# A change to a kernel

A Trainium2 kernel in raw Bass. Each change is traced through the code before it is run; then its result is given, and at the end why.

## The inputs

The reference program's inputs, by name, type and shape:

~~~text
x: float32 [6250, 512]
src: int32 [100000]
dst: int32 [100000]
L0_gnn_W_src: float32 [512, 512]
L0_gnn_b_src: float32 [512]
L0_gnn_W_dst: float32 [512, 512]
L0_gnn_b_dst: float32 [512]
L0_gnn_W_val: float32 [512, 512]
L0_gnn_b_val: float32 [512]
L0_gnn_attn_l: float32 [8, 64]
L0_gnn_attn_r: float32 [8, 64]
L0_ffn_Wr: float32 [512, 8]
L0_ffn_br: float32 [8]
L0_ffn_W1: float32 [8, 512, 256]
L0_ffn_b1: float32 [8, 256]
L0_ffn_W2: float32 [8, 256, 512]
L0_ffn_b2: float32 [8, 512]
~~~

## The kernel

This version passes the check below. Parts that the changes do not touch are left out, as marked.

~~~python
from contextlib import ExitStack
import concourse.bass as bass
from concourse import mybir
F32 = mybir.dt.float32
BF16 = mybir.dt.bfloat16
I32 = mybir.dt.int32
ALU = mybir.AluOpType
ACT = mybir.ActivationFunctionType
AX_X = mybir.AxisListType.X
RMAX = bass.bass_isa.ReduceOp.max
P = 128
N = 6250
E = 100000
D = 512
KC = D // P
H = 8
HD = D // H
NT = -(-N // P)
# ... lines 19 to 24 stand in the diff
Q = 8
WG = 4
# ... lines 27 to 29 left out
S = 4
SCH = 7
ROW = D + H
SUM = D + 3 * H
NX = 8
HID = 256
FT = NT + NX - 1
XROW = D + 2
NEG_SLOPE = 0.2
LN_EPS = 1e-5
BANK = 512
FAR = 1 << 20
assert STEPS == NWORD * WORD and NG == NPASS * Q and SCH * P >= STEPS + Q * G and EPAD >= E
class Chain:
    def __init__(self, eng, sem):
        self.eng, self.sem, self.n, self.made = eng, sem, 0, 0
    def __call__(self, ins):
        ins.then_inc(self.sem, 1)
        self.n, self.made = self.n + 1, self.made + 1
        self.eng.wait_ge(self.sem, self.n)
def wait(eng, sem, value):
    if not isinstance(value, int) or value > 0:
        eng.wait_ge(sem, value)
def looped(eng, chain, first, last, body):
    per, base, before = (chain.per, chain.n, chain.made) if chain else (0, 0, 0)
# ... lines 55 to 61 left out
def below(count):
    return lambda t: not isinstance(t, int) or t < count
def tiles(eng, chain, count, ring, step, straight=1):
    def one_pass(k):
        before = chain.made if chain else 0
        for r in range(ring):
            if not isinstance(k, int) or ring * k + r < count:
                step(ring * k + r, r, k)
        if chain and isinstance(k, int):
            chain.per = chain.made - before
    last = count // ring - 1
    for k in range(straight):
        one_pass(k)
    looped(eng, chain, straight, last, one_pass)
    for k in range(last, -(-count // ring)):
        one_pass(k)
def carry_wait(dve, c):
    dve.tensor_scalar(c.junk[:, 0:1], c.junk[:, 1:2], 1.0, None, ALU.mult)
def tensors(nc, ctx, tag):
    sb = lambda name, shape, dt=F32: ctx.enter_context(nc.sbuf_tensor(f"{tag}_{name}", shape, dt))
    ps = lambda name, shape, dt=F32: ctx.enter_context(nc.psum_tensor(f"{tag}_ps_{name}", shape, dt))
    sem = lambda name: ctx.enter_context(nc.semaphore(f"{tag}_{name}"))
    return sb, ps, sem
def constants(nc, c):
    with ExitStack() as ctx:
        _, _, sem = tensors(nc, ctx, "cst")
        made, ordered = sem("made"), sem("ordered")
        block = ctx.enter_context(nc.Block())
        @block.gpsimd
        def _(pool):
            pool.iota(c.lane_i[:, :], pattern=[[1, P]], base=0, channel_multiplier=0).then_inc(made, 1)
            pool.iota(c.part_i[:, :], pattern=[[0, 1]], base=0, channel_multiplier=1).then_inc(made, 1)
            pool.iota(c.step_i[:, :], pattern=[[P, SCH]], base=0, channel_multiplier=1).then_inc(made, 1)
            pool.iota(c.count_i[:, :], pattern=[[1, STEPS + 1]], base=0, channel_multiplier=0).then_inc(made, 1)
        @block.vector
        def _(dve):
            link = Chain(dve, ordered)
            dve.wait_ge(made, 4)
            dve.tensor_copy(c.step[:, :], c.step_i[:, :])
            dve.tensor_copy(c.count[:, :], c.count_i[:, :])
            dve.memset(c.ones[:, :], 1.0)
            dve.memset(c.zeros_bf[:, :], 0.0)
            dve.memset(c.junk[:, :], 0.0)
            dve.memset(c.eps[:, :], LN_EPS)
            link(dve.tensor_copy(c.lane[:, :], c.lane_i[:, :]))
# ... lines 107 to 121 stand in the diff
        std = sb("std", [P, 2, 1])
        rstd = sb("rstd", [P, 2, 1])
        xn = sb("xn", [P, 2, D])
        xT = sb("xT", [P, 2, D])
        row = sb("row", [P, 2, ROW])
# ... lines 127 to 133 stand in the diff
        transposed, copied, projected, row_ready = sem("transposed"), sem("copied"), sem("projected"), sem("row_ready")
        ordered = sem("ordered")
        exists = below(NT)
# ... lines 137 to 149 stand in the diff
                sp.dma_start(xt[0:n, r], x[bass.ds(i * P, n), :]).then_inc(x_in[r], 16)
            def store(i, s):
                sp.wait_ge(row_ready, i + 1)
                sp.dma_start(table[bass.ds(i * P, P), :], row[:, s]).then_inc(row_out[s], 16)
            def step(i, r, k):
                if exists(i + 3):
# ... lines 156 to 159 left out
            tiles(sp, None, NT, 4, step)
            sp.wait_ge(row_out[0], 16 * (NT // 2 + 1))
            sp.wait_ge(row_out[1], 16 * (NT // 2))
# ... lines 163 to 178 stand in the diff
                link(dve.bn_stats(stats[:, s], xt[:, r]))
                carry_wait(dve, c)
                dve.bn_aggr(mv[:, s], stats[:, s]).then_inc(moments, 1)
                dve.wait_ge(moments, i + 1)
                dve.wait_ge(std_ready, i + 1)
                link(dve.reciprocal(rstd[:, s], std[:, s]))
                wait(dve, transposed, i - 1)
                dve.tensor_scalar(xn[:, s], xt[:, r], mv[:, s, 0:1], rstd[:, s], ALU.subtract, ALU.mult).then_inc(xn_ready, 1)
            def evacuate(i, s, turn):
# ... lines 188 to 196 stand in the diff
                if exists(i + 2):
                    normalise(i + 2, (r + 2) % 4, k + (r + 2) // 4)
                evacuate(i, r % 2, 2 * k + r // 2)
            tiles(dve, link, NT, 4, step)
        @block.scalar
        def _(act):
            def root(i, s):
                act.wait_ge(moments, i + 1)
                act.activation(std[:, s], mv[:, s, 1:2], ACT.Sqrt, bias=c.eps[:, 0:1]).then_inc(std_ready, 1)
            def copy(i, s):
                act.wait_ge(transposed, i + 1)
                wait(act, projected, i - 1)
                act.copy(xT[:, s], ps_t[s][:, :]).then_inc(copied, 1)
            root(0, 0)
            copy(0, 0)
            root(1, 1)
            def step(i, r, k):
                if exists(i + 2):
                    root(i + 2, r % 2)
                if exists(i + 1):
                    copy(i + 1, (r + 1) % 2)
            tiles(act, None, NT, 4, step)
        @block.tensor
        def _(pe):
            def transpose(i, s):
                pe.wait_ge(xn_ready, i + 1)
                wait(pe, copied, i - 1)
                for k in range(KC):
                    ins = pe.transpose(ps_t[s][:, k * P:(k + 1) * P], xn[:, s, k * P:(k + 1) * P], c.ident[:, :])
                ins.then_inc(transposed, 1)
            def project(i, s):
# ... lines 228 to 256 stand in the diff
        tile_i = sb("tile_i", [P, SCH], I32)
        rows_i = sb("rows_i", [P, 2, SCH, P], I32)
        rows_f = sb("rows_f", [P, 2, SCH, P])
        passed = sb("passed", [NT, STEPS + 1])
        brow = sb("brow", [1, STEPS + 1])
# ... lines 262 to 272 stand in the diff
        ps_r = [ps(f"r{i}", [P, P]) for i in range(2)]
        pads_ready, padded, dst_in = sem("pads_ready"), sem("padded"), sem("dst_in")
        counted, summed, tiles_ready = sem("counted"), sem("summed"), sem("tiles_ready")
# ... lines 276 to 282 stand in the diff
            sp.dma_start(src_pad[0:E].rearrange("(a b) -> a b", b=800), src.rearrange("(a b) -> a b", b=800)).then_inc(padded, 16)
            sp.dma_start(dst_pad[0:E].rearrange("(a b) -> a b", b=800), dst.rearrange("(a b) -> a b", b=800)).then_inc(padded, 16)
            sp.wait_ge(pads_ready, 2)
# ... lines 286 to 299 stand in the diff
                    pool.indirect_dma_start(
                        out=rows_i[:, which, ch], out_offset=None, in_=pad_rows.rearrange("(t e) -> t e", e=P),
                        in_offset=bass.IndirectOffsetOnAxis(ap=tile_i[:, ch:ch + 1], axis=0)).then_inc(rows_in, 16)
            pool.wait_ge(rows_in, 16 * 2 * SCH)
# ... lines 304 to 329 stand in the diff
                                       accum_out=block_of[:, ch]))
            link(dve.tensor_tensor(tile_f[:, :], c.step[:, :], block_of[:, :, 0], ALU.subtract))
            link(dve.tensor_scalar(tile_f[:, :], tile_f[:, :], float(ET - 1), None, ALU.min))
            dve.tensor_copy(tile_i[:, :], tile_f[:, :]).then_inc(tiles_ready, 1)
            dve.tensor_scalar(passed[:, :], c.count[0:NT, :], lcol[:, 0:1], None, ALU.is_gt).then_inc(passed_ready, 1)
# ... lines 335 to 338 left out
            link(dve.tensor_tensor(flags, brow[:, 1:STEPS + 1], brow[:, 0:STEPS], ALU.subtract))
            link(dve.tensor_tensor(flag[:, :, :], flag[:, :, :], bits[:, :, :].broadcast_to([1, NWORD, WORD]), ALU.mult))
# ... lines 341 to 358 stand in the diff
            for ch in range(SCH):
                ins = dve.tensor_scalar(rows_f[:, 1, ch], rows_f[:, 1, ch], block_of[:, ch], None, ALU.subtract)
            link(ins)
            dve.engine_nop().then_inc(rows_ready, 1)
# ... lines 363 to 365 left out
                ch = n % SCH
                dve.tensor_copy(out[:, ch * P:(ch + 1) * P], ps_r[n % 2][:, :]).then_inc(kept, 1)
# ... lines 368 to 375 stand in the diff
                      start=True, stop=True).then_inc(brow_done, 1)
            pe.wait_ge(rows_ready, 1)
# ... lines 378 to 383 stand in the diff
        index = sb("index", [P, Q, G], I32)
        rows = sb("rows", [P, Q, G, ROW])
# ... lines 386 to 392 left out
        z2 = sb("z2", [P, S, G, H])
# ... lines 394 to 402 left out
        ps_den = ps("den", [P, 2 * BANK])
        indexed, gathered = sem("indexed"), [sem(f"gathered{q}") for q in range(Q)]
        hot_ready, hot_turned, hot_copied = sem("hot_ready"), sem("hot_turned"), sem("hot_copied")
        er_ready, logits_ready, weights_ready = sem("er_ready"), sem("logits_ready"), sem("weights_ready")
        messages_ready, summed = sem("messages_ready"), sem("summed")
# ... lines 408 to 410 left out
        ordered, filled = sem("ordered"), sem("filled")
        block = ctx.enter_context(nc.Block())
        @block.sync
        def _(sp):
            sp.sem_inc(out_free, 2)
            def store(b, s, turn):
                sp.wait_ge(block_read, b + 2)
                sp.dma_start(sums[bass.ds(b * P, P), :], out[:, s * SUM:(s + 1) * SUM]).then_inc(block_out[s], 16)
                sp.wait_ge(block_out[s], 16 * (turn + 1))
                sp.sem_inc(out_free, 1)
            with sp.Fori(0, NT // 2) as k:
                for s in range(2):
                    store(2 * k + s, s, k)
            store(NT - 1, 0, NT // 2)
        @block.gpsimd
        def _(pool):
            pool.memset(junk[:, :], 0.0).then_inc(filled, 1)
            pool.wait_ge(filled, 1)
            def gather(g, q):
                pool.wait_ge(indexed, g + 1)
                pool.tensor_tensor(junk[:, q:q + 1], junk[:, Q:Q + 1], junk[:, Q:Q + 1], ALU.add).then_inc(filled, 1)
                for j in range(G):
                    pool.indirect_dma_start(
                        out=rows[:, q, j], out_offset=None, in_=table,
                        in_offset=bass.IndirectOffsetOnAxis(ap=index[:, q, j:j + 1], axis=0)).then_inc(gathered[q], 16)
            def one_pass(k):
                for q in range(Q):
                    gather(Q * k + q, q)
            one_pass(0)
            looped(pool, None, 1, NPASS, one_pass)
            for g in range(NG, NG + 2):
                gather(g, g % Q)
        @block.vector
        def _(dve):
# ... lines 445 to 447 left out
            def hots(g, q):
                wait(dve, summed, g - Q + 1)
                for j in range(G):
                    ins = dve.tensor_scalar(hot16[:, q, j], lane16[:, :], c.step_dst[:, bass.ds(g * G + j, 1)], None, ALU.is_equal)
# ... lines 452 to 560 left out
        def _(pe):
# ... lines 562 to 567 left out
            def spread(g, b, e):
# ... lines 569 to 571 left out
                for j in range(G):
                    for part in range(3):
                        ins = pe.matmul(ps_er[e][:, j], hotT[:, b, j], stage[:, b, j, part], start=part == 0, stop=part == 2)
# ... lines 575 to 592 left out
            def accumulate(g, q):
# ... lines 594 to 597 left out
                with pe.If(((word >> (q % WG * G)) & (2 ** G - 1)) != 0):
                    for j in range(G):
                        with pe.If(((word >> (q % WG * G + j)) & 1) == 1):
# ... lines 601 to 605 left out
                            ins = open_block()
                            if j == G - 1:
                                ins.then_inc(summed, 1)
                        with pe.Else():
                            ins = step_products(q, j)
                            if j == G - 1:
                                ins.then_inc(summed, 1)
                with pe.Else():
                    for j in range(G):
                        ins = step_products(q, j)
                    ins.then_inc(summed, 1)
# ... lines 617 to 635 left out
def node_update_phase(nc, c, x, sums, x1_rows, Wr, br):
    with ExitStack() as ctx:
        sb, ps, sem = tensors(nc, ctx, "upd")
        wr = sb("wr", [P, KC, NX])
        brb = sb("brb", [P, NX])
        agg = sb("agg", [P, 4, SUM])
        xt = sb("xt", [P, 4, D])
# ... lines 643 to 649 stand in the diff
        xT = sb("xT", [P, 2, D])
        ps_t = [ps(f"t{i}", [P, D]) for i in range(2)]
        ps_r = [ps(f"r{i}", [P, NX]) for i in range(2)]
# ... lines 653 to 658 stand in the diff
        exists = below(NT)
        block = ctx.enter_context(nc.Block())
        @block.sync
        def _(sp):
            sp.dma_start(wr[:, :, :], Wr.rearrange("(k p) n -> p k n", p=P)).then_inc(weights_in, 16)
            sp.dma_start(brb[:, :], br.rearrange("(o n) -> o n", o=1).broadcast_to([P, NX])).then_inc(weights_in, 16)
            def load(i, r):
                wait(sp, added, i - 3)
                n = NLAST if isinstance(i, int) and i == NT - 1 else P
                sp.dma_start(agg[:, r], sums[bass.ds(i * P, P), :]).then_inc(tile_in[r], 16)
                sp.dma_start(xt[0:n, r], x[bass.ds(i * P, n), :]).then_inc(tile_in[r], 16)
            def store(i, s):
                sp.wait_ge(xn_ready, i + 1)
                sp.dma_start(x1_rows[bass.ds(i * P, P), :], row[:, s]).then_inc(row_out[s], 16)
            def step(i, r, k):
                if exists(i + 3):
# ... lines 675 to 677 left out
                load(i, i)
# ... lines 679 to 728 stand in the diff
                act.copy(xT[:, s], ps_t[s][:, :]).then_inc(copied, 1)
            root(0, 0)
            root(1, 1)
            copy(0, 0)
            def step(i, r, k):
                if exists(i + 2):
                    root(i + 2, r % 2)
                if exists(i + 1):
                    copy(i + 1, (r + 1) % 2)
            tiles(act, None, NT, 4, step)
        @block.tensor
        def _(pe):
            def transpose(i, s):
                pe.wait_ge(xn_ready, i + 1)
                wait(pe, copied, i - 1)
                for k in range(KC):
                    ins = pe.transpose(ps_t[s][:, k * P:(k + 1) * P], xn[:, s, k * P:(k + 1) * P], c.ident[:, :])
                ins.then_inc(transposed, 1)
            def route(i, s):
                pe.wait_ge(copied, i + 1)
                wait(pe, routes_read, i - 1)
                for k in range(KC):
                    ins = pe.matmul(ps_r[s][:, :], xT[:, s, k * P:(k + 1) * P], wr[:, k], start=k == 0, stop=k == KC - 1)
                ins.then_inc(routed, 1)
            pe.wait_ge(weights_in, 32)
            transpose(0, 0)
            def step(i, r, k):
                if exists(i + 1):
# ... lines 757 to 763 stand in the diff
        score = sb("score", [P, NT, NX])
# ... lines 765 to 769 left out
        tiles = sb("tiles", [P, NX])
        tiles_i = sb("tiles_i", [P, NX], I32)
# ... lines 772 to 786 left out
        ps_list = ps("list", [P, FT])
# ... lines 788 to 793 stand in the diff
        @block.vector
        def _(dve):
            link = Chain(dve, ordered)
            route = c.route[:, :].rearrange("p (t e) -> p t e", e=NX)
            dve.memset(zeros[:, :], 0.0)
            dve.tensor_scalar(beyond[:, :], c.part[:, :], float(NLAST), None, ALU.is_ge)
            link(dve.tensor_scalar(rank8[:, :], c.lane[:, 0:NX], -1.0, float(NX), ALU.mult, ALU.add))
            link(dve.tensor_reduce(best[:, :], route, AX_X, ALU.max))
# ... lines 802 to 807 left out
            dve.engine_nop().then_inc(chosen_ready, 1)
# ... lines 809 to 833 left out
            for t in range(NT):
                wait(dve, listed, t - 1)
# ... lines 836 to 846 left out
            link(dve.scalar_tensor_tensor(listed_f[:, 1], ps_list[:, :], -1.0, listed_f[:, 0], ALU.add, ALU.add))
            link(dve.tensor_copy(c.nodes[:, :], listed_f[:, 1]))
        @block.tensor
        def _(pe):
            pe.wait_ge(chosen_ready, 1)
            flat = chosen[:, :, :].rearrange("p t e -> p (t e)")
            pe.matmul(ps_in[:, :], c.upper[:, :], flat, start=True, stop=True)
            pe.matmul(ps_tot[:, :], c.ones[:, :], flat, start=True, stop=True).then_inc(counted, 1)
# ... lines 855 to 869 stand in the diff
        h = sb("h", [P, 2, HID])
        hT = sb("hT", [P, 2, HID])
        yo = sb("yo", [P, 2, D])
        ps_x = [ps(f"x{i}", [P, D]) for i in range(2)]
# ... lines 874 to 893 stand in the diff
                if t >= R:
                    pool.wait_ge(y_ready, t - R + 1)
                pool.indirect_dma_start(out=rows[:, t % R], out_offset=None, in_=x1_rows,
                                        in_offset=bass.IndirectOffsetOnAxis(ap=c.nodes[:, t:t + 1], axis=0)).then_inc(gathered[t % R], 16)
# ... lines 898 to 909 left out
        def _(dve):
            link = Chain(dve, ordered)
            def normalise(t, r, turn):
                dve.wait_ge(gathered[r], 16 * (turn + 1))
                wait(dve, x_turned, t - 1)
                dve.tensor_scalar(xn[:, r % 2], rows[:, r, 0:D], rows[:, r, D:D + 1], rows[:, r, D + 1:XROW],
                                  ALU.subtract, ALU.mult).then_inc(xn_ready, 1)
# ... lines 917 to 932 stand in the diff
            ahead = {}
            def step(t, r, k):
                if exists(t + 3):
# ... lines 936 to 947 left out
        def _(act):
            def copy(t, s):
                act.wait_ge(x_turned, t + 1)
                wait(act, h_done, t - 1)
                act.copy(xT[:, s], ps_x[s][:, :]).then_inc(xT_ready, 1)
            def relu(t, s):
                act.wait_ge(h_turned, t + 1)
                wait(act, y_done, t - 1)
                act.activation(hT[:, s], ps_t[:, s], ACT.Relu).then_inc(hT_ready, 1)
            copy(0, 0)
            copy(1, 1)
            def step(t, r, k):
                relu(t, r % 2)
                if exists(t + 2):
                    copy(t + 2, r % 2)
            tiles(act, None, FT, R, step)
        @block.tensor
        def _(pe):
            def turn_x(t, s):
                pe.wait_ge(xn_ready, t + 1)
                wait(pe, xT_ready, t - 1)
                for k in range(KC):
                    ins = pe.transpose(ps_x[s][:, k * P:(k + 1) * P], xn[:, s, k * P:(k + 1) * P], c.ident[:, :])
                ins.then_inc(x_turned, 1)
            def first(t, s, e):
# ... lines 973 to 979 stand in the diff
                pe.wait_ge(h_ready, t + 1)
                wait(pe, hT_ready, t - 1)
                for k in range(HC):
                    ins = pe.transpose(ps_t[:, s, k * P:(k + 1) * P], h[:, s, k * P:(k + 1) * P], c.ident[:, :])
                ins.then_inc(h_turned, 1)
            def second(t, s, e):
# ... lines 986 to 997 stand in the diff
            ahead = {}
            def step(t, r, k):
                turn_h(t, r % 2)
                if exists(t + 2):
# ... lines 1002 to 1012 left out
class Shared:
    def __init__(self, nc, ctx):
        sb = lambda name, shape, dt=F32: ctx.enter_context(nc.sbuf_tensor(name, shape, dt))
# ... lines 1016 to 1020 left out
        self.part = sb("part", [P, 1])
        self.step = sb("step", [P, SCH])
        self.count = sb("count", [P, STEPS + 1])
        self.ones = sb("ones", [P, P])
        self.zeros_bf = sb("zeros_bf", [P, D], BF16)
        self.junk = sb("junk", [1, 2])
        self.eps = sb("eps", [P, 1])
        self.ident = sb("ident", [P, P])
        self.upper = sb("upper", [P, P])
        self.logit = sb("logit", [P, NT * 2 * H])
        self.logit3 = sb("logit3", [P, (NT + 1) * 3 * 2 * H], BF16)
        self.step_src = sb("step_src", [P, SCH * P], I32)
        self.step_dst = sb("step_dst", [P, SCH * P])
        self.control = sb("control", [1, NWORD + 2], I32)
# ... lines 1035 to 1040 stand in the diff
    dst_pad = nc.dram_tensor("dst_pad", (EPAD,), I32).ap()
    sums = nc.dram_tensor("sums", (NT * P, SUM), F32).ap()
    x1_rows = nc.dram_tensor("x1_rows", (NT * P, XROW), F32).ap()
# ... lines 1044 to 1055 stand in the diff
    import numpy as np
    import concourse.bacc as bacc
# ... lines 1058 to 1067 left out
~~~

## The check

Each version is built for the chip and then run in the instruction-level simulator with its race detector on. The run must end, and the outputs must be finite and agree with the reference within bounds. A version can fail by a data race, a semaphore race, a deadlock, NaN or inf, wrong values, a read of memory that it has not written, or a refusal by the build. The simulator fills memory that was never written with NaN and refuses most reads of bytes that still belong to an earlier tile.

## Change 1, to the kernel above

~~~diff
--- before.py
+++ after.py
@@ -19,6 +19,7 @@
 NLAST = N - (NT - 1) * P
 ET = 784
 EPAD = ET * P
+FC = 7
 STEPS = ET + NT - 1
 G = 4
 NG = STEPS // G
@@ -107,15 +108,9 @@
             link(dve.tensor_copy(c.part[:, :], c.part_i[:, :]))
             dve.tensor_scalar(c.ident[:, :], c.lane[:, :], c.part[:, 0:1], None, ALU.is_equal)
             dve.tensor_scalar(c.upper[:, :], c.lane[:, :], c.part[:, 0:1], None, ALU.is_gt)
-def node_phase(nc, c, x, W_src, b_src, W_dst, b_dst, W_val, b_val, attn_l, attn_r, table):
+def node_phase(nc, c, w, x, table):
     with ExitStack() as ctx:
         sb, ps, sem = tensors(nc, ctx, "nod")
-        wval = sb("wval", [P, KC, D])
-        wlog = sb("wlog", [P, 2, KC, D])
-        attn = sb("attn", [P, 2, D])
-        bias = sb("bias", [P, 3, D])
-        wel = sb("wel", [P, KC, 2, H])
-        bel = sb("bel", [P, 2, H])
         xt = sb("xt", [P, 4, D])
         stats = sb("stats", [P, 2, 6])
         mv = sb("mv", [P, 2, 2])
@@ -127,7 +122,6 @@
         ps_t = [ps(f"t{i}", [P, D]) for i in range(2)]
         ps_v = [ps(f"v{i}", [P, D]) for i in range(2)]
         ps_e = [ps(f"e{i}", [P, 2 * H]) for i in range(2)]
-        weights_in, weights_ready = sem("weights_in"), sem("weights_ready")
         x_in = [sem(f"x_in{i}") for i in range(4)]
         row_out = [sem(f"row_out{i}") for i in range(2)]
         moments, std_ready, xn_ready = sem("moments"), sem("std_ready"), sem("xn_ready")
@@ -137,13 +131,6 @@
         block = ctx.enter_context(nc.Block())
         @block.sync
         def _(sp):
-            sp.dma_start(wval[:, :, :], W_val.rearrange("(k p) n -> p k n", p=P)).then_inc(weights_in, 16)
-            sp.dma_start(wlog[:, 0], W_src.rearrange("(k p) n -> p k n", p=P)).then_inc(weights_in, 16)
-            sp.dma_start(wlog[:, 1], W_dst.rearrange("(k p) n -> p k n", p=P)).then_inc(weights_in, 16)
-            for i, a in enumerate((attn_l, attn_r)):
-                sp.dma_start(attn[:, i], a.rearrange("(o h) f -> o (h f)", o=1).broadcast_to([P, D])).then_inc(weights_in, 16)
-            for i, b in enumerate((b_val, b_src, b_dst)):
-                sp.dma_start(bias[:, i], b.rearrange("(o n) -> o n", o=1).broadcast_to([P, D])).then_inc(weights_in, 16)
             def load(i, r):
                 wait(sp, xn_ready, i - 3)
                 n = NLAST if isinstance(i, int) and i == NT - 1 else P
@@ -163,16 +150,6 @@
         @block.vector
         def _(dve):
             link = Chain(dve, ordered)
-            dve.wait_ge(weights_in, 16 * 8)
-            for i in range(2):
-                for k in range(KC):
-                    link(dve.tensor_tensor(wlog[:, i, k], wlog[:, i, k], attn[:, i], ALU.mult))
-                link(dve.tensor_tensor(bias[:, 1 + i], bias[:, 1 + i], attn[:, i], ALU.mult))
-                for k in range(KC):
-                    link(dve.tensor_reduce(wel[:, k, i], wlog[:, i, k].rearrange("p (h f) -> p h f", h=H), AX_X, ALU.add))
-                ins = dve.tensor_reduce(bel[:, i], bias[:, 1 + i].rearrange("p (h f) -> p h f", h=H), AX_X, ALU.add)
-                link(ins)
-            dve.engine_nop().then_inc(weights_ready, 1)
             def normalise(i, r, turn):
                 s = r % 2
                 dve.wait_ge(x_in[r], 16 * (turn + 1))
@@ -188,9 +165,9 @@
                 dve.wait_ge(projected, i + 1)
                 wait(dve, row_out[s], 16 * turn)
                 link(dve.tensor_tensor(c.logit[:, bass.ds(i * 2 * H, 2 * H)], ps_e[s][:, :],
-                                       bel[:, :, :].rearrange("p a h -> p (a h)"), ALU.add))
+                                       w.bel[:, :, :].rearrange("p a h -> p (a h)"), ALU.add))
                 dve.tensor_scalar(row[:, s, D:ROW], c.logit[:, bass.ds(i * 2 * H, H)], 1.0, None, ALU.mult)
-                dve.tensor_tensor(row[:, s, 0:D], ps_v[s][:, :], bias[:, 0], ALU.add).then_inc(row_ready, 1)
+                dve.tensor_tensor(row[:, s, 0:D], ps_v[s][:, :], w.bias[:, 0], ALU.add).then_inc(row_ready, 1)
             normalise(0, 0, 0)
             normalise(1, 1, 0)
             def step(i, r, k):
@@ -228,29 +205,27 @@
                 pe.wait_ge(copied, i + 1)
                 wait(pe, row_ready, i - 1)
                 for k in range(KC):
-                    pe.matmul(ps_v[s][:, :], xT[:, s, k * P:(k + 1) * P], wval[:, k], start=k == 0, stop=k == KC - 1)
+                    pe.matmul(ps_v[s][:, :], xT[:, s, k * P:(k + 1) * P], w.wval[:, k], start=k == 0, stop=k == KC - 1)
                 for k in range(KC):
                     ins = pe.matmul(ps_e[s][:, :], xT[:, s, k * P:(k + 1) * P],
-                                    wel[:, k].rearrange("p a h -> p (a h)"), start=k == 0, stop=k == KC - 1)
+                                    w.wel[:, k].rearrange("p a h -> p (a h)"), start=k == 0, stop=k == KC - 1)
                 ins.then_inc(projected, 1)
-            pe.wait_ge(weights_ready, 1)
             transpose(0, 0)
             def step(i, r, k):
                 if exists(i + 1):
                     transpose(i + 1, (r + 1) % 2)
                 project(i, r % 2)
             tiles(pe, None, NT, 4, step)
-def edge_phase(nc, c, src, dst, src_pad, dst_pad):
+def edge_phase(nc, c, w, src, dst, W_src, b_src, W_dst, b_dst, W_val, b_val, attn_l, attn_r, src_pad, dst_pad):
     with ExitStack() as ctx:
         sb, ps, sem = tensors(nc, ctx, "edg")
         pad = sb("pad", [1, 2, EPAD - E], I32)
-        dst_i = sb("dst_i", [P, ET], I32)
-        dst_f = sb("dst_f", [P, ET])
-        below = sb("below", [P, NT, 1])
-        scratch = sb("scratch", [P, ET])
-        last_i = sb("last_i", [P, NT], I32)
+        dst_i = sb("dst_i", [ET // FC, FC, P], I32)
+        firsts = sb("firsts", [ET // FC, FC])
+        ends = sb("ends", [P, NT])
+        starts = sb("starts", [ET // FC, FC, NT])
+        scratch = sb("scratch", [P, NT])
         last = sb("last", [P, NT])
-        lcol_i = sb("lcol_i", [NT, 1], I32)
         lcol = sb("lcol", [NT, 1])
         block_of = sb("block_of", [P, SCH, 1])
         tile_f = sb("tile_f", [P, SCH])
@@ -262,11 +237,6 @@
         bits = sb("bits", [1, 1, WORD])
         flag = sb("flag", [1, NWORD, WORD])
         word = sb("word", [1, NWORD])
-        top = sb("top", [P, 2, H])
-        gtop = sb("gtop", [P, 2, H])
-        z = sb("z", [P, NT, H])
-        z2 = sb("z2", [P, NT, H])
-        rest = sb("rest", [P, NT * 2 * H])
         ps_c = ps("c", [P, NT])
         ps_l = ps("l", [NT, 1])
         ps_b = ps("b", [1, 2, 512])
@@ -276,7 +246,7 @@
         rows_in, rows_ready = sem("rows_in"), sem("rows_ready")
         passed_ready, brow_done = sem("passed_ready"), sem("brow_done")
         turned, kept, ordered = sem("turned"), sem("kept"), sem("ordered")
-        tops_ready, tops_all = sem("tops_ready"), sem("tops_all")
+        weights_in = sem("weights_in")
         block = ctx.enter_context(nc.Block())
         @block.sync
         def _(sp):
@@ -286,14 +256,18 @@
             sp.dma_start(src_pad[E:EPAD].rearrange("(o n) -> o n", o=1), pad[:, 0]).then_inc(padded, 16)
             sp.dma_start(dst_pad[E:EPAD].rearrange("(o n) -> o n", o=1), pad[:, 1]).then_inc(padded, 16)
             sp.wait_ge(padded, 64)
-            sp.dma_start(dst_i[:, :], dst_pad.rearrange("(p n) -> p n", p=P)).then_inc(dst_in, 16)
+            sp.dma_start(dst_i[:, :, :], dst_pad.rearrange("(p j e) -> p j e", j=FC, e=P)).then_inc(dst_in, 16)
+            sp.dma_start(w.wval[:, :, :], W_val.rearrange("(k p) n -> p k n", p=P)).then_inc(weights_in, 16)
+            sp.dma_start(w.wlog[:, 0], W_src.rearrange("(k p) n -> p k n", p=P)).then_inc(weights_in, 16)
+            sp.dma_start(w.wlog[:, 1], W_dst.rearrange("(k p) n -> p k n", p=P)).then_inc(weights_in, 16)
+            for i, a in enumerate((attn_l, attn_r)):
+                sp.dma_start(w.attn[:, i], a.rearrange("(o h) f -> o (h f)", o=1).broadcast_to([P, D])).then_inc(weights_in, 16)
+            for i, b in enumerate((b_val, b_src, b_dst)):
+                sp.dma_start(w.bias[:, i], b.rearrange("(o n) -> o n", o=1).broadcast_to([P, D])).then_inc(weights_in, 16)
         @block.gpsimd
         def _(pool):
             pool.memset(pad[:, 0], 0).then_inc(pads_ready, 1)
             pool.memset(pad[:, 1], FAR).then_inc(pads_ready, 1)
-            pool.wait_ge(tops_ready, 2)
-            pool.partition_all_reduce(gtop[:, :, :].rearrange("p a h -> p (a h)"),
-                                      top[:, :, :].rearrange("p a h -> p (a h)"), P, RMAX).then_inc(tops_all, 1)
             pool.wait_ge(tiles_ready, 1)
             for which, pad_rows in enumerate((src_pad, dst_pad)):
                 for ch in range(SCH):
@@ -304,26 +278,19 @@
         @block.vector
         def _(dve):
             link = Chain(dve, ordered)
-            el = c.logit[:, :].rearrange("p (t a h) -> p t a h", a=2, h=H)
-            link(dve.tensor_reduce(top[:, 0], el[:, :, 0].rearrange("p t h -> p h t"), AX_X, ALU.max))
-            link(dve.tensor_scalar(z[:, :, :], el[:, :, 0], -1.0, None, ALU.mult))
-            dve.tensor_reduce(top[:, 1], z[:, :, :].rearrange("p t h -> p h t"), AX_X, ALU.max).then_inc(tops_ready, 2)
-            dve.wait_ge(tops_ready, 2)
+            link(dve.tensor_scalar(ends[:, :], c.count[:, 0:NT], float(P), float(P), ALU.mult, ALU.add))
+            link(dve.memset(ends[:, NT - 1:NT], float(2 * FAR)))
             for j in range(WORD):
                 dve.memset(bits[:, :, j:j + 1], float(1 << j))
             dve.wait_ge(dst_in, 16)
-            link(dve.tensor_copy(dst_f[:, :], dst_i[:, :]))
-            for b in range(NT):
-                end = float(P * (b + 1)) if b < NT - 1 else float(2 * FAR)
-                link(dve.tensor_scalar(scratch[:, :], dst_f[:, :], end, 0.0, ALU.is_lt, ALU.add, accum_out=below[:, b]))
+            link(dve.tensor_copy(firsts[:, :], dst_i[:, :, 0]))
+            for j in range(FC):
+                ins = dve.tensor_scalar(starts[:, j], ends[0:ET // FC, :], firsts[:, j:j + 1], None, ALU.is_gt)
+            link(ins)
             dve.engine_nop().then_inc(counted, 1)
             dve.wait_ge(summed, 1)
-            for n, ints, out, add in ((ps_c[:, :], last_i[:, :], last[:, :], c.count[:, 0:NT]),
-                                      (ps_l[:, :], lcol_i[:, :], lcol[:, :], c.part[0:NT, 0:1])):
+            for n, out, add in ((ps_c[:, :], last[:, :], c.count[:, 0:NT]), (ps_l[:, :], lcol[:, :], c.part[0:NT, 0:1])):
                 link(dve.tensor_scalar(out, n, -1.0, 0.0, ALU.add, ALU.max))
-                link(dve.tensor_copy(ints, out))
-                link(dve.tensor_scalar(ints, ints, 7, None, ALU.arith_shift_right))
-                link(dve.tensor_copy(out, ints))
                 link(dve.tensor_tensor(out, out, add, ALU.add))
             for ch in range(SCH):
                 link(dve.tensor_scalar(scratch[:, 0:NT], last[:, :], c.step[:, ch:ch + 1], 0.0, ALU.is_lt, ALU.add,
@@ -341,18 +308,17 @@
             link(dve.tensor_reduce(word[:, :], flag[:, :, :], AX_X, ALU.add))
             dve.memset(c.control[:, NWORD:], 0)
             link(dve.tensor_copy(c.control[:, 0:NWORD], word[:, :]))
-            dve.wait_ge(tops_all, 1)
-            shift = el[:, :, 0]
-            link(dve.tensor_tensor(z[:, :, :], el[:, :, 1], gtop[:, 0:1].broadcast_to([P, NT, H]), ALU.add))
-            link(dve.scalar_tensor_tensor(shift, z[:, :, :], NEG_SLOPE, z[:, :, :], ALU.mult, ALU.max))
-            link(dve.tensor_copy(rest[:, :], c.logit[:, :]))
-            rests = rest[:, :].rearrange("p (t l) -> p t l", t=NT)
-            parts = c.logit3[:, 0:NT * 6 * H].rearrange("p (t a l) -> p t a l", t=NT, a=3)
-            dve.memset(c.logit3[:, NT * 6 * H:], 0.0)
-            for part in range(3):
-                link(dve.tensor_copy(parts[:, :, part], rests))
-                if part < 2:
-                    link(dve.tensor_tensor(rests, rests, parts[:, :, part], ALU.subtract))
+            dve.wait_ge(weights_in, 16 * 7)
+            for i in range(2):
+                for k in range(KC):
+                    dve.tensor_tensor(w.wlog[:, i, k], w.wlog[:, i, k], w.attn[:, i], ALU.mult)
+                ins = dve.tensor_tensor(w.bias[:, 1 + i], w.bias[:, 1 + i], w.attn[:, i], ALU.mult)
+            link(ins)
+            for i in range(2):
+                for k in range(KC):
+                    dve.tensor_reduce(w.wel[:, k, i], w.wlog[:, i, k].rearrange("p (h f) -> p h f", h=H), AX_X, ALU.add)
+                ins = dve.tensor_reduce(w.bel[:, i], w.bias[:, 1 + i].rearrange("p (h f) -> p h f", h=H), AX_X, ALU.add)
+            link(ins)
             dve.wait_ge(rows_in, 16 * 2 * SCH)
             link(dve.tensor_copy(rows_f[:, :, :, :], rows_i[:, :, :, :]))
             link(dve.tensor_scalar(block_of[:, :, :], block_of[:, :, :], float(P), None, ALU.mult))
@@ -368,8 +334,11 @@
         @block.tensor
         def _(pe):
             pe.wait_ge(counted, 1)
-            pe.matmul(ps_c[:, :], c.ones[:, :], below[:, :, 0], start=True, stop=True)
-            pe.matmul(ps_l[:, :], below[:, :, 0], c.ones[:, 0:1], start=True, stop=True).then_inc(summed, 1)
+            for j in range(FC):
+                pe.matmul(ps_c[:, :], c.ones[0:ET // FC, :], starts[:, j], start=j == 0, stop=j == FC - 1)
+            for j in range(FC):
+                ins = pe.matmul(ps_l[:, :], starts[:, j], c.ones[0:ET // FC, 0:1], start=j == 0, stop=j == FC - 1)
+            ins.then_inc(summed, 1)
             pe.wait_ge(passed_ready, 1)
             pe.matmul(ps_b[:, 0, :], c.ones[0:NT, 0:1], passed[:, 0:512], start=True, stop=True)
             pe.matmul(ps_b[:, 1, 0:STEPS + 1 - 512], c.ones[0:NT, 0:1], passed[:, 512:STEPS + 1],
@@ -378,6 +347,36 @@
             for n in range(2 * SCH):
                 wait(pe, kept, n - 1)
                 pe.transpose(ps_r[n % 2][:, :], rows_f[:, n // SCH, n % SCH], c.ident[:, :]).then_inc(turned, 1)
+def shift_phase(nc, c):
+    with ExitStack() as ctx:
+        sb, _, sem = tensors(nc, ctx, "shi")
+        top = sb("top", [P, H])
+        gtop = sb("gtop", [P, H])
+        z = sb("z", [P, NT, H])
+        rest = sb("rest", [P, NT * 2 * H])
+        top_ready, top_all, ordered = sem("top_ready"), sem("top_all"), sem("ordered")
+        block = ctx.enter_context(nc.Block())
+        @block.gpsimd
+        def _(pool):
+            pool.wait_ge(top_ready, 1)
+            pool.partition_all_reduce(gtop[:, :], top[:, :], P, RMAX).then_inc(top_all, 1)
+        @block.vector
+        def _(dve):
+            link = Chain(dve, ordered)
+            el = c.logit[:, :].rearrange("p (t a h) -> p t a h", a=2, h=H)
+            dve.tensor_reduce(top[:, :], el[:, :, 0].rearrange("p t h -> p h t"), AX_X, ALU.max).then_inc(top_ready, 1)
+            dve.wait_ge(top_all, 1)
+            shift = el[:, :, 0]
+            link(dve.tensor_tensor(z[:, :, :], el[:, :, 1], gtop[:, :].unsqueeze(1).broadcast_to([P, NT, H]), ALU.add))
+            link(dve.scalar_tensor_tensor(shift, z[:, :, :], NEG_SLOPE, z[:, :, :], ALU.mult, ALU.max))
+            link(dve.tensor_copy(rest[:, :], c.logit[:, :]))
+            rests = rest[:, :].rearrange("p (t l) -> p t l", t=NT)
+            parts = c.logit3[:, 0:NT * 6 * H].rearrange("p (t a l) -> p t a l", t=NT, a=3)
+            dve.memset(c.logit3[:, NT * 6 * H:], 0.0)
+            for part in range(3):
+                link(dve.tensor_copy(parts[:, :, part], rests))
+                if part < 2:
+                    link(dve.tensor_tensor(rests, rests, parts[:, :, part], ALU.subtract))
 def message_phase(nc, c, table, sums):
     with ExitStack() as ctx:
         sb, ps, sem = tensors(nc, ctx, "msg")
@@ -643,7 +642,6 @@
         den = sb("den", [P, 2, H])
         rst = sb("rst", [P, 2, D])
         stats = sb("stats", [P, 2, 6])
-        mv = sb("mv", [P, 2, 2])
         std = sb("std", [P, 2, 1])
         row = sb("row", [P, 2, XROW])
         xn = sb("xn", [P, 2, D])
@@ -653,6 +651,7 @@
         weights_in = sem("weights_in")
         tile_in = [sem(f"tile_in{i}") for i in range(4)]
         row_out = [sem(f"row_out{i}") for i in range(2)]
+        den_ready, averaged = sem("den_ready"), sem("averaged")
         added, moments, std_ready, xn_ready = sem("added"), sem("moments"), sem("std_ready"), sem("xn_ready")
         transposed, copied, routed, routes_read, ordered = (sem("transposed"), sem("copied"), sem("routed"),
                                                             sem("routes_read"), sem("ordered"))
@@ -679,50 +678,64 @@
             tiles(sp, None, NT, 4, step)
             sp.wait_ge(row_out[0], 16 * (NT // 2 + 1))
             sp.wait_ge(row_out[1], 16 * (NT // 2))
+        @block.gpsimd
+        def _(pool):
+            def average(i, r, k):
+                s = r % 2
+                pool.wait_ge(den_ready, i + 1)
+                wait(pool, added, i - 1)
+                pool.tensor_tensor(rst[:, s].rearrange("p (h f) -> p h f", h=H),
+                                   agg[:, r, 0:D].rearrange("p (h f) -> p h f", h=H),
+                                   den[:, s].unsqueeze(2).broadcast_to([P, H, HD]), ALU.mult).then_inc(averaged, 1)
+            tiles(pool, None, NT, 4, average)
         @block.vector
         def _(dve):
             link = Chain(dve, ordered)
             dve.wait_ge(weights_in, 32)
-            def update(i, r, k):
-                s, turn = r % 2, 2 * k + r // 2
+            def denominator(i, r, k):
+                s = r % 2
                 dve.wait_ge(tile_in[r], 32 * (k + 1))
                 link(dve.tensor_reduce(den[:, s], agg[:, r, D:SUM].rearrange("p (a h) -> p h a", a=3), AX_X, ALU.add))
                 link(dve.tensor_scalar(den[:, s], den[:, s], 1e-16, None, ALU.max))
-                link(dve.reciprocal(den[:, s], den[:, s]))
-                link(dve.tensor_tensor(rst[:, s].rearrange("p (h f) -> p h f", h=H),
-                                       agg[:, r, 0:D].rearrange("p (h f) -> p h f", h=H),
-                                       den[:, s].unsqueeze(2).broadcast_to([P, H, HD]), ALU.mult))
+                dve.reciprocal(den[:, s], den[:, s]).then_inc(den_ready, 1)
+            def add(i, r, k):
+                s, turn = r % 2, 2 * k + r // 2
+                dve.wait_ge(averaged, i + 1)
                 wait(dve, row_out[s], 16 * turn)
                 dve.tensor_tensor(row[:, s, 0:D], xt[:, r], rst[:, s], ALU.add).then_inc(added, 1)
                 dve.wait_ge(added, i + 1)
                 link(dve.bn_stats(stats[:, s], row[:, s, 0:D]))
                 carry_wait(dve, c)
-                dve.bn_aggr(mv[:, s], stats[:, s]).then_inc(moments, 1)
+                dve.bn_aggr(row[:, s, D:XROW], stats[:, s]).then_inc(moments, 1)
             def normalise(i, s):
                 dve.wait_ge(std_ready, i + 1)
-                dve.tensor_copy(row[:, s, D:D + 1], mv[:, s, 0:1])
                 link(dve.reciprocal(row[:, s, D + 1:XROW], std[:, s]))
                 wait(dve, transposed, i - 1)
-                dve.tensor_scalar(xn[:, s], row[:, s, 0:D], mv[:, s, 0:1], row[:, s, D + 1:XROW],
+                dve.tensor_scalar(xn[:, s], row[:, s, 0:D], row[:, s, D:D + 1], row[:, s, D + 1:XROW],
                                   ALU.subtract, ALU.mult).then_inc(xn_ready, 1)
             def keep_routes(i, s):
                 dve.wait_ge(routed, i + 1)
                 dve.tensor_tensor(c.route[:, bass.ds(i * NX, NX)], ps_r[s][:, :], brb[:, :], ALU.add).then_inc(routes_read, 1)
-            update(0, 0, 0)
-            update(1, 1, 0)
+            denominator(0, 0, 0)
+            denominator(1, 1, 0)
+            add(0, 0, 0)
+            denominator(2, 2, 0)
+            add(1, 1, 0)
             normalise(0, 0)
             def step(i, r, k):
                 if exists(i + 1):
                     normalise(i + 1, (r + 1) % 2)
+                if exists(i + 3):
+                    denominator(i + 3, (r + 3) % 4, k + (r + 3) // 4)
                 if exists(i + 2):
-                    update(i + 2, (r + 2) % 4, k + (r + 2) // 4)
+                    add(i + 2, (r + 2) % 4, k + (r + 2) // 4)
                 keep_routes(i, r % 2)
             tiles(dve, link, NT, 4, step)
         @block.scalar
         def _(act):
             def root(i, s):
                 act.wait_ge(moments, i + 1)
-                act.activation(std[:, s], mv[:, s, 1:2], ACT.Sqrt, bias=c.eps[:, 0:1]).then_inc(std_ready, 1)
+                act.activation(std[:, s], row[:, s, D + 1:XROW], ACT.Sqrt, bias=c.eps[:, 0:1]).then_inc(std_ready, 1)
             def copy(i, s):
                 act.wait_ge(transposed, i + 1)
                 wait(act, routed, i - 1)
@@ -757,7 +770,7 @@
                     transpose(i + 1, (r + 1) % 2)
                 route(i, r % 2)
             tiles(pe, None, NT, 4, step)
-def route_phase(nc, c):
+def route_phase(nc, c, f, W1, b1, W2, b2):
     with ExitStack() as ctx:
         sb, ps, sem = tensors(nc, ctx, "rou")
         best = sb("best", [P, NT])
@@ -788,6 +801,13 @@
         made, ordered, chosen_ready, counted = sem("made"), sem("ordered"), sem("chosen_ready"), sem("counted")
         placed, listed = sem("placed"), sem("listed")
         block = ctx.enter_context(nc.Block())
+        @block.sync
+        def _(sp):
+            sp.dma_start(f.b1b[:, :], b1.rearrange("(o e) n -> o (e n)", o=1).broadcast_to([P, NX * HID])).then_inc(f.loaded, 16)
+            sp.dma_start(f.b2b[:, :], b2.rearrange("(o e) n -> o (e n)", o=1).broadcast_to([P, NX * D])).then_inc(f.loaded, 16)
+            for e in range(NX):
+                sp.dma_start(f.w1[:, :, e * HID:(e + 1) * HID], W1[e].rearrange("(k p) n -> p k n", p=P)).then_inc(f.loaded, 16)
+                sp.dma_start(f.w2[:, :, e * D:(e + 1) * D], W2[e].rearrange("(k p) n -> p k n", p=P)).then_inc(f.loaded, 16)
         @block.gpsimd
         def _(pool):
             pool.iota(node_i[:, :], pattern=[[P, NT]], base=1, channel_multiplier=1).then_inc(made, 1)
@@ -855,15 +875,11 @@
             for t in range(NT):
                 pe.wait_ge(placed, t + 1)
                 pe.matmul(ps_list[:, :], place[:, t % 2], value[:, t % 2], start=t == 0, stop=t == NT - 1).then_inc(listed, 1)
-def ffn_phase(nc, c, x1_rows, W1, b1, W2, b2, y):
+def ffn_phase(nc, c, f, x1_rows, y):
     R = 8
     HC = HID // P
     with ExitStack() as ctx:
         sb, ps, sem = tensors(nc, ctx, "ffn")
-        w1 = sb("w1", [P, KC, NX * HID])
-        w2 = sb("w2", [P, HC, NX * D])
-        b1b = sb("b1b", [P, NX * HID])
-        b2b = sb("b2b", [P, NX * D])
         rows = sb("rows", [P, R, XROW])
         xn = sb("xn", [P, 2, D])
         xT = sb("xT", [P, 2, D])
@@ -874,20 +890,12 @@
         ps_h = ps("h", [P, 2, HID])
         ps_t = ps("t", [P, 2, HID])
         ps_y = [ps(f"y{i}", [P, D]) for i in range(2)]
-        w_in = sem("w_in")
         gathered = [sem(f"gathered{i}") for i in range(R)]
         y_out = [sem(f"y_out{i}") for i in range(2)]
         xn_ready, x_turned, xT_ready, h_done, h_ready = sem("xn_ready"), sem("x_turned"), sem("xT_ready"), sem("h_done"), sem("h_ready")
         h_turned, hT_ready, y_done, y_ready, ordered = sem("h_turned"), sem("hT_ready"), sem("y_done"), sem("y_ready"), sem("ordered")
         block = ctx.enter_context(nc.Block())
         exists = below(FT)
-        @block.sync
-        def _(sp):
-            sp.dma_start(b1b[:, :], b1.rearrange("(o e) n -> o (e n)", o=1).broadcast_to([P, NX * HID])).then_inc(w_in, 16)
-            sp.dma_start(b2b[:, :], b2.rearrange("(o e) n -> o (e n)", o=1).broadcast_to([P, NX * D])).then_inc(w_in, 16)
-            for e in range(NX):
-                sp.dma_start(w1[:, :, e * HID:(e + 1) * HID], W1[e].rearrange("(k p) n -> p k n", p=P)).then_inc(w_in, 16)
-                sp.dma_start(w2[:, :, e * D:(e + 1) * D], W2[e].rearrange("(k p) n -> p k n", p=P)).then_inc(w_in, 16)
         @block.gpsimd
         def _(pool):
             def gather(t):
@@ -917,16 +925,16 @@
             def hidden(t, s, e):
                 dve.wait_ge(h_done, t + 1)
                 wait(dve, h_turned, t - 1)
-                dve.tensor_tensor(h[:, s], ps_h[:, s], b1b[:, bass.ds(e * HID, HID)], ALU.add).then_inc(h_ready, 1)
+                dve.tensor_tensor(h[:, s], ps_h[:, s], f.b1b[:, bass.ds(e * HID, HID)], ALU.add).then_inc(h_ready, 1)
             def result(t, r, e, turn):
                 s = r % 2
                 dve.wait_ge(y_done, t + 1)
                 wait(dve, y_out[s], 16 * turn)
-                link(dve.tensor_tensor(yo[:, s], ps_y[s][:, :], b2b[:, bass.ds(e * D, D)], ALU.add))
+                link(dve.tensor_tensor(yo[:, s], ps_y[s][:, :], f.b2b[:, bass.ds(e * D, D)], ALU.add))
                 dve.tensor_tensor(yo[:, s], yo[:, s], rows[:, r, 0:D], ALU.add).then_inc(y_ready, 1)
             def expert(t):
                 return dve.value_load(c.expert[0:1, bass.ds(t, 1)], min_val=0, max_val=NX - 1)
-            dve.wait_ge(w_in, 16 * (2 + 2 * NX))
+            dve.wait_ge(f.loaded, 16 * (2 + 2 * NX))
             for t in range(3):
                 normalise(t, t, 0)
             hidden(0, 0, expert(0))
@@ -973,7 +981,7 @@
                 pe.wait_ge(xT_ready, t + 1)
                 wait(pe, h_ready, t - 1)
                 for k in range(KC):
-                    ins = pe.matmul(ps_h[:, s], xT[:, s, k * P:(k + 1) * P], w1[:, k, bass.ds(e * HID, HID)],
+                    ins = pe.matmul(ps_h[:, s], xT[:, s, k * P:(k + 1) * P], f.w1[:, k, bass.ds(e * HID, HID)],
                                     start=k == 0, stop=k == KC - 1)
                 ins.then_inc(h_done, 1)
             def turn_h(t, s):
@@ -986,12 +994,12 @@
                 pe.wait_ge(hT_ready, t + 1)
                 wait(pe, y_ready, t - 1)
                 for k in range(HC):
-                    ins = pe.matmul(ps_y[s][:, :], hT[:, s, k * P:(k + 1) * P], w2[:, k, bass.ds(e * D, D)],
+                    ins = pe.matmul(ps_y[s][:, :], hT[:, s, k * P:(k + 1) * P], f.w2[:, k, bass.ds(e * D, D)],
                                     start=k == 0, stop=k == HC - 1)
                 ins.then_inc(y_done, 1)
             def expert(t):
                 return pe.value_load(c.expert[0:1, bass.ds(t, 1)], min_val=0, max_val=NX - 1)
-            pe.wait_ge(w_in, 16 * (2 + 2 * NX))
+            pe.wait_ge(f.loaded, 16 * (2 + 2 * NX))
             turn_x(0, 0)
             turn_x(1, 1)
             first(0, 0, expert(0))
@@ -1035,6 +1043,23 @@
         self.route = sb("route", [P, NT * NX])
         self.nodes = sb("nodes", [P, FT], I32)
         self.expert = sb("expert", [1, FT], I32)
+class ProjectionWeights:
+    def __init__(self, nc, ctx):
+        sb = lambda name, shape: ctx.enter_context(nc.sbuf_tensor(name, shape, F32))
+        self.wval = sb("wval", [P, KC, D])
+        self.wlog = sb("wlog", [P, 2, KC, D])
+        self.attn = sb("attn", [P, 2, D])
+        self.bias = sb("bias", [P, 3, D])
+        self.wel = sb("wel", [P, KC, 2, H])
+        self.bel = sb("bel", [P, 2, H])
+class FfnWeights:
+    def __init__(self, nc, ctx):
+        sb = lambda name, shape: ctx.enter_context(nc.sbuf_tensor(name, shape, F32))
+        self.w1 = sb("w1", [P, KC, NX * HID])
+        self.w2 = sb("w2", [P, HID // P, NX * D])
+        self.b1b = sb("b1b", [P, NX * HID])
+        self.b2b = sb("b2b", [P, NX * D])
+        self.loaded = ctx.enter_context(nc.semaphore("ffn_weights_loaded"))
 def gnn_ffn(nc, x, src, dst, W_src, b_src, W_dst, b_dst, W_val, b_val, attn_l, attn_r, Wr, br, W1, b1, W2, b2, y):
     table = nc.dram_tensor("node_table", (NT * P, ROW), F32).ap()
     src_pad = nc.dram_tensor("src_pad", (EPAD,), I32).ap()
@@ -1044,12 +1069,16 @@
     with ExitStack() as ctx:
         c = Shared(nc, ctx)
         constants(nc, c)
-        node_phase(nc, c, x, W_src, b_src, W_dst, b_dst, W_val, b_val, attn_l, attn_r, table)
-        edge_phase(nc, c, src, dst, src_pad, dst_pad)
+        with ExitStack() as projections:
+            w = ProjectionWeights(nc, projections)
+            edge_phase(nc, c, w, src, dst, W_src, b_src, W_dst, b_dst, W_val, b_val, attn_l, attn_r, src_pad, dst_pad)
+            node_phase(nc, c, w, x, table)
+        shift_phase(nc, c)
         message_phase(nc, c, table, sums)
         node_update_phase(nc, c, x, sums, x1_rows, Wr, br)
-        route_phase(nc, c)
-        ffn_phase(nc, c, x1_rows, W1, b1, W2, b2, y)
+        f = FfnWeights(nc, ctx)
+        route_phase(nc, c, f, W1, b1, W2, b2)
+        ffn_phase(nc, c, f, x1_rows, y)
 _INS = ["x", "src", "dst"] + ["L0_gnn_" + n for n in ("W_src", "b_src", "W_dst", "b_dst", "W_val", "b_val", "attn_l", "attn_r")] \
     + ["L0_ffn_" + n for n in ("Wr", "br", "W1", "b1", "W2", "b2")]
 def kernel(**inputs):
~~~

### Trace

1. Hunks in order.
 - `FC = 7` is new.
 - `node_phase` loses its weight buffers, eight weight DMAs, the DVE folding and the waits on `weights_in` and `weights_ready`; it reads `w.wval`, `w.wel`, `w.bias`, `w.bel`.
 - `edge_phase` gets `dst_i [112,7,128]`, `firsts`, `ends`, `starts`, a narrower `scratch`, counting by tile firsts, the weight DMAs on `weights_in`, and the folding.
 - `shift_phase` takes over the logit maximum and the `logit3` split.
 - `node_update_phase` moves the average to Pool with `den_ready` and `averaged`, and puts the moments in `row[:, s, D:XROW]`.
 - `route_phase` loads the FFN weights on `f.loaded`; `ffn_phase` reads them.
 - Two weight classes and a new phase order follow.

2. Tile counting. ET // FC = 784 / 7 = 112 partitions, so partition p, index j holds tile 7p + j, and `dst_i[:, :, 0]` is that tile's first destination. `ends[b]` = 128·b + 128 and the last column is 2·FAR. `starts[p, j, b]` is 1 where `ends[b]` exceeds the first. Is the sum the old quantity? The old one was (count − 1) >> 7. With destinations in order, the number of tiles whose first lies below the end is ceil(count/128), and minus one this equals the old value; both clamp at 0. Padding holds FAR, below 2·FAR, so the last block counts 784 and gets 783 as before. Values agree.

3. Matmuls for the count. `c.ones[0:112, :]` with `starts[:, j]` of [112, 49] gives [128, 49] for `ps_c`; the swapped pair gives [49, 1] for `ps_l`. Could the `ps_l` group clear bits of `ps_c`? The seven `ps_c` products are issued before the first `ps_l` product, and the PSUM page of the Trainium skill says that `first_mm` clears bits and keeps data, so a finished sum survives. `summed` rises on the last product, and matmuls complete in program order. DVE reads after `summed` ≥ 1. Nothing is wrong here.

4. `starts` ordering on DVE: seven `tensor_scalar` writes, then `link(ins)` on the seventh, then the nop raising `counted`. The queue is FIFO and the link waits for the last one's completion. `ends` and `firsts` are each linked before use.

5. Weight DMAs in `edge_phase`, counted one by one on `weights_in`: `w.wval` makes 16; `w.wlog[:, 0]` 32; `w.wlog[:, 1]` 48; the two `w.attn` loads 64 and 80; the three `w.bias` loads 96, 112 and 128. That is eight DMAs and a full count of 128.

6. The wait is `dve.wait_ge(weights_in, 16 * 7)`, which is 112. The removed code waited for `16 * 8` over the same eight transfers. Is one of the eight meant to be excluded, perhaps because DVE does not read it? DVE does not read `w.wval` or `w.bias[:, 0]` here, but a count cannot pick a transfer. It reads both halves of `w.wlog`, both `w.attn` rows, `w.bias[:, 1]` and `w.bias[:, 2]`. The last of these is the eighth transfer, `b_dst`.

7. Does anything else order the eighth transfer before the DVE reads? The DVE waits before it are `dst_in`, `summed` and, between, the wait for `brow` in lines left out; the DMAs behind those are not the weight loads. `dst_in` is raised by an earlier DMA on the same queue. No printed wait on SP for `weights_in` exists, and SP signals nothing after these loads. Only the block's end comes later, and the read is inside the block.

8. Could queue order make 112 mean the first seven? The DMA page says that completion is not FIFO per issuing engine, and that two DMAs in flight on one semaphore can fill each other's counts. All eight are in flight together with no wait between. So 112 can be made of any seven transfers, or of parts of all eight: different increments meet the same wait. Even under strict order, `dve.tensor_tensor(w.bias[:, 1 + i], w.bias[:, 1 + i], w.attn[:, i], ALU.mult)` at i = 1 reads and overwrites `w.bias[:, 2]` with its load unordered. This is a real fault: first the ambiguous wait, then the access behind it.

9. Rest of the folding: products for both i, one link, reductions, one link; `w.wel` and `w.bel` are finished before the next phase's block. The order of the products and reductions closes with `link(ins)`.

10. Pool average. `average(i)` waits for `den_ready` ≥ i + 1 and `added` ≥ i − 1. Can `denominator(i+2)` overwrite `den[s]` while Pool reads it? DVE order is denominators 0, 1, add 0, denominator 2: `add(0)` waited for `averaged` ≥ 1. At step 0, `denominator(3)` follows `add(1)`, which waited for `averaged` ≥ 2. At step 20, `denominator(23)` follows `add(21)` from step 19. At the end, step 45 makes 48 and step 46 finds none. `rst[s]` is reused after `added` ≥ i − 1, and `agg[r]` is reloaded after `added` ≥ i − 3, behind the average. No cycle: `average(2)` needs `denominator(2)` and `add(0)` only. All Pool operands are in SBUF.

11. Moments in `row`. `bn_aggr` of tile i writes columns 512 and 513 after `row_out[s]` ≥ 16·turn; for i = 2 that is 16, the store of tile 0. ScalarE reads column 513 after `moments`; DVE overwrites it after `std_ready`; the store waits for `xn_ready`. The mean in column 512 stays put, so the dropped copy is not missed.

12. FFN weights: 2 + 16 DMAs give 16 · 18 = 288, the value both consumers await, so this wait takes the whole count. `shift_phase` reads `c.logit` after `node_phase`, and `gtop` after `top_all`; `unsqueeze(1)` gives [P, 1, H] as the old slice did.

13. Weighing. One fault stands: a wait for 112 of 128 while eight transfers share `weights_in`. It does not depend on the data. Met first is the wait itself, which different increments can satisfy; the unordered access to `w.bias[:, 2]` comes after it and could be the report instead. Wrong values are less likely, since the loads were issued long before the read. The forecast is a semaphore race, with a data race as the alternative.

Verdict before the run: it fails with a semaphore race (chance of passing: 4 in 100).

### Result

The version failed with a semaphore race.

~~~text
SemaphoreRace: DVE (I-228) waits for semaphore $115 edg_weights_in >= 112, which can be met by SP (I-94) (incremented it to 16), SP (I-95) (incremented it to 32), SP (I-96) (incremented it to 48), SP (I-97) (incremented it to 64), SP (I-98) (incremented it to 80), SP (I-99) (incremented it to 96), SP (I-100) (incremented it to 112) and also by SP (I-95) (incremented it to 32), SP (I-96) (incremented it to 48), SP (I-97) (incremented it to 64), SP (I-98) (incremented it to 80), SP (I-99) (incremented it to 96), SP (I-100) (incremented it to 112), SP (I-101) (incremented it to 128): on hardware the wait may pass after either.
~~~

## Trying a fix

Steps 5 to 8 found this fault. The message's DVE wait on `edg_weights_in` >= 112 is `dve.wait_ge(weights_in, 16 * 7)`; its SP I-94 to I-101 are the eight weight loads, which count to 128. Only the full 128 names one set of increments, so the wait must ask for `16 * 8`.

~~~diff
--- before.py
+++ after.py
@@ -309,5 +309,5 @@
             dve.memset(c.control[:, NWORD:], 0)
             link(dve.tensor_copy(c.control[:, 0:NWORD], word[:, :]))
-            dve.wait_ge(weights_in, 16 * 7)
+            dve.wait_ge(weights_in, 16 * 8)
             for i in range(2):
                 for k in range(KC):
~~~

With 128 awaited, all eight increments are needed, so no other set can meet the wait, and `w.bias[:, 2]` is loaded before DVE multiplies it. The count is reachable: one, two, two and three loads. Two other shared counts, 288 on `f.loaded` and 32 in the node update, are complete. What remains is a second fault that the early stop hid, in the Pool average or the moments in `row`; steps 10 to 12 found none in the flow. Chance of passing: 93 in 100.

The patched version passed the check.

The pass confirms the cause and the count of 128. The patch cures the fault: DVE now starts folding after all eight loads, and every part of the change stays. It gives up only a start on 112 of the 128, which one count shared by eight loads in flight cannot make safe. Steps 10 to 12 show no fault that this check reports. The patched version was not run on a chip.

## Why change 1 failed

Where a wait counts DMAs in flight, an increment that it does not count is safe only if it is ordered after the wait or after the counted increments. The eighth was neither: the DMA page of the Trainium skill says completion is not FIFO per issuing engine. Before the change `16 * 8` left none uncounted.

A chip is exposed too: a load in flight can be read stale or land over the product; damage is possible, not certain.

The trace in hindsight. The forecast was right. Step 6 decided it by setting 112 against eight transfers, and step 8 gave the rule that makes the wait ambiguous. Step 5's recount holds.

Step 7 rests partly on left-out lines around `brow`, but it only asks whether another wait covers the eighth load, and the result agrees with its answer. The unordered access to `w.bias[:, 2]` named in step 8 follows from the same wait; the patched version does not have it.

To carry over. When loads move to another phase and their wait is rewritten, recount the DMAs on that semaphore: a wait for less than the total of transfers in flight together names no particular transfer.
